# A change to a kernel

A Trainium2 kernel in raw Bass. Each change is traced through the code before it is run; then its result is given, and at the end why.

## The inputs

From the reference program:

~~~python
kernel_name = 'mk_early_fusion_d1_tok_img1024_r4_e7c503'
~~~

The reference program's inputs, by name, type and shape:

~~~text
x: float32 [32, 3, 224, 224]
txt: float32 [32, 128, 256]
L0_tok_W: float32 [256, 588]
L0_tok_b: float32 [256]
L0_attn_scale1: float32 [256]
L0_attn_scale2: float32 [256]
L0_attn_gamma: float32 [256]
L0_attn_qkv_w: float32 [768, 256]
L0_attn_proj_w: float32 [256, 256]
L0_attn_proj_b: float32 [256]
L0_attn_conv1_w: float32 [512, 256]
L0_attn_conv1_b: float32 [512]
L0_attn_conv2_w: float32 [256, 512]
L0_attn_conv2_b: float32 [256]
L0_ffn_W_fc: float32 [1024, 256]
L0_ffn_ln_w: float32 [1024]
L0_ffn_ln_b: float32 [1024]
L0_ffn_W_proj: float32 [256, 1024]
~~~

## The kernel

This version passes the check below. Parts that the changes do not touch are left out, as marked.

~~~python
import numpy as np
from contextlib import ExitStack
import concourse.bass as bass
from concourse import mybir
P = 128
BATCHES = 32
GRID, PATCH, CHANNELS = 16, 14, 3
PATCHES = GRID * GRID
PIXELS = CHANNELS * PATCH * PATCH
TEXT = 128
TOKENS = PATCHES + TEXT
TILES = TOKENS // P
IMAGE_TILES = PATCHES // P
DIM = 256
GROUPS = DIM // P
HEADS, HEAD = 16, 16
GROUP_HEADS = P // HEAD
HIDDEN = 512
HIDDEN_TILES = HIDDEN // P
WIDE = 1024
WIDE_TILES = WIDE // P
PAIRS = WIDE_TILES // 2
FULL = PIXELS // P
REST = PIXELS - FULL * P
LN_EPS = 1e-5
RMS_EPS = 1e-6
WEIGHT_SCALE = 64.0
KV_SCALE = 1.0 / 64
Q_SCALE = 16384.0
OUT_SCALE = 8.0
GELU_SCALE = 16.0
ATTN_SCALE = OUT_SCALE * WEIGHT_SCALE
MLP_SCALE = GELU_SCALE * WEIGHT_SCALE
RMS_FACTOR = (DIM ** 0.5 + RMS_EPS) / DIM ** 0.5
DEN_EPS = 1e-6 * Q_SCALE * KV_SCALE
FIRST_LOOPED, LAST_LOOPED = 4, 29
def build(nc, image, text, tok_w, tok_b, columns, rows, qkv_w, proj_w, conv1_w, conv2_w, fc_w,
          ffn_w, out):
    fp32, fp16, bf16 = mybir.dt.float32, mybir.dt.float16, mybir.dt.bfloat16
    ALU, ACT, AX = mybir.AluOpType, mybir.ActivationFunctionType, mybir.AxisListType
    out_v = out.rearrange("b (t p) e -> b p t e", p=P)
    ctx = ExitStack()
    with ctx:
        def sb(name, shape, dt=fp32):
            return ctx.enter_context(nc.sbuf_tensor(name, shape, dt))
        def sem(name):
            return ctx.enter_context(nc.semaphore(name))
        tok_hi, tok_lo = (sb(f"tok_{s}", [P, FULL + 1, DIM], fp16) for s in ("hi", "lo"))
        qkv_hi, qkv_lo = (sb(f"qkv_{s}", [P, GROUPS, 3 * DIM], fp16) for s in ("hi", "lo"))
        proj_hi, proj_lo = (sb(f"proj_{s}", [P, GROUPS, DIM], fp16) for s in ("hi", "lo"))
        conv1_hi, conv1_lo = (sb(f"conv1_{s}", [P, GROUPS, HIDDEN], fp16) for s in ("hi", "lo"))
        conv2_hi, conv2_lo = (sb(f"conv2_{s}", [P, HIDDEN_TILES, DIM], fp16) for s in ("hi", "lo"))
# ... lines 53 to 69 left out
        rows_all = sb("rows_all", [P, 3 * DIM])
        gamma_all, proj_b_all, conv2_b_all = (rows_all[:, n * DIM:(n + 1) * DIM] for n in range(3))
        tok_raw = sb("tok_raw", [P, FULL + 1, DIM])
        qkv_raw = sb("qkv_raw", [P, GROUPS, 3 * DIM])
        proj_raw = sb("proj_raw", [P, GROUPS, DIM])
        bias_rest = sb("bias_rest", [P, DIM])
        bias_part = sb("bias_part", [P, DIM], bf16)
        absolute_sum = sb("absolute_sum", [P, 2])
        ones_f = sb("ones_f", [P, P])
        threshold = sb("threshold", [P, 2, 3])
        pixels = [sb(f"pixels{p}", [P, FULL + 1, PATCHES]) for p in range(2)]
        pixels_hi, pixels_lo = (sb(f"pixels_{s}", [P, FULL + 1, PATCHES], fp16) for s in ("hi", "lo"))
        h = [sb(f"h{p}", [P, TILES, DIM]) for p in range(2)]
# ... lines 83 to 89 left out
        aT_hi, aT_lo = (sb(f"aT_{s}", [P, GROUPS, TOKENS], fp16) for s in ("hi", "lo"))
# ... lines 91 to 95 left out
        q_hi, q_lo = (sb(f"q_{s}", [P, GROUPS, TOKENS], fp16) for s in ("hi", "lo"))
        kv = sb("kv", [P, GROUPS, P + GROUP_HEADS])
        kv_hi, kv_lo = (sb(f"kv_{s}", [P, GROUPS, P + GROUP_HEADS], fp16) for s in ("hi", "lo"))
# ... lines 99 to 101 left out
        readT_hi, readT_lo = (sb(f"readT_{s}", [P, GROUPS, TOKENS], fp16) for s in ("hi", "lo"))
        x1 = sb("x1", [P, TILES, DIM])
        unread1 = sb("unread1", [P, TILES, DIM], bf16)
        squares1 = sb("squares1", [P, TILES])
        rms = sb("rms", [P, TILES])
# ... lines 107 to 109 left out
        xT_hi, xT_lo = (sb(f"xT_{s}", [P, GROUPS, TOKENS], fp16) for s in ("hi", "lo"))
        hid = sb("hid", [P, HIDDEN_TILES, TOKENS])
        hid_hi, hid_lo = (sb(f"hid_{s}", [P, HIDDEN_TILES, TOKENS], fp16) for s in ("hi", "lo"))
        h2 = sb("h2", [P, TILES, DIM])
        h2s = [sb(f"h2s{p}", [P, TILES, DIM]) for p in range(2)]
        stats2 = sb("stats2", [P, TILES, 6])
        mv2 = sb("mv2", [P, TILES, 2])
        var2 = sb("var2", [P, TILES])
        rstd2 = sb("rstd2", [P, TILES])
        hn = sb("hn", [P, TILES, DIM])
        hT_hi, hT_lo = (sb(f"hT_{s}", [P, GROUPS, TOKENS], fp16) for s in ("hi", "lo"))
        g = sb("g", [P, WIDE_TILES, TOKENS])
        g_square = sb("g_square", [P, WIDE_TILES, TOKENS])
        g_part, square_part = (sb(f"{s}_part", [P, 2, TOKENS]) for s in ("g", "square"))
        g_total, square_total = (sb(f"{s}_total", [P, TOKENS]) for s in ("g", "square"))
        g_mean = sb("g_mean", [P, TILES])
        g_minus_mean = sb("g_minus_mean", [P, TILES])
        g_square_mean = sb("g_square_mean", [P, TILES])
        g_mean_square = sb("g_mean_square", [P, TILES])
        g_var = sb("g_var", [P, TILES])
        g_rstd = sb("g_rstd", [P, TILES])
        gw_hi, gw_lo = (sb(f"gw_{s}", [P, WIDE_TILES, TOKENS], fp16) for s in ("hi", "lo"))
# ... lines 132 to 135 left out
        RAW = GROUPS * WIDE
# ... lines 137 to 140 left out
        unread_abs = [x[:, 0:RAW] for x in (gw_hi_flat, gw_lo_flat)]
        below = gw_hi_flat[:, 0:RAW]
        hid_flat = hid[:, :, :].rearrange("p n f -> p (n f)")
        ln_b_wide, ln_w_wide = (x[:, 0:WIDE].rearrange("p (n f) -> p n f", n=WIDE_TILES) for x in (hid_flat, fc_raw))
        BANK = 512
        A, B, C, D = (ctx.enter_context(nc.psum_tensor(f"pair_{s}", [P, 2 * BANK], fp32)) for s in "ABCD")
        def by_token(pair):
            return pair[:, 0:TILES * DIM].rearrange("p (t e) -> p t e", t=TILES)
        def by_channel(pair):
            return pair[:, :].rearrange("p (g n) -> p g n", g=2)[:, :, 0:TOKENS]
# ... lines 151 to 157 left out
        ND = P + GROUP_HEADS
# ... lines 159 to 164 left out
        sums_ps = C[:, BANK + DIM:BANK + DIM + 2 * TILES]
# ... lines 166 to 185 left out
        pe_sums = sem("pe_sums")
# ... lines 187 to 190 left out
        act_g, act_g_square = ([sem(f"act_{s}{j}") for j in range(PAIRS)] for s in ("g", "g_square"))
# ... lines 192 to 206 left out
        pool_g_part, pool_square_part = ([None] + [sem(f"pool_{s}_part{j}") for j in range(1, PAIRS)]
                                         for s in ("g", "square"))
        pool_g_total, pool_square_total = (sem(f"pool_{s}_total") for s in ("g", "square"))
        def reached(engine, semaphore, count):
            if not isinstance(count, int) or count > 0:
                engine.wait_ge(semaphore, count)
        class Step:
            def __init__(self, pair, parity):
                self.looped = not isinstance(pair, int)
                step = 2 * pair + parity
                self.parity = parity
                self.embed, self.attn, self.mlp, self.ffn, self.fetch = (
                    step + d if self.looped or 0 <= step + d < BATCHES else None
                    for d in (1, 0, -1, -2, 2))
                if self.looped:
                    self.pair = pair
                else:
                    self.pair = step // 2
        def run(engine, body, ahead=None):
            for step in range(-1, FIRST_LOOPED):
                if ahead and step in ahead:
                    ahead[step]()
                body(Step(step // 2, step % 2))
            with engine.Fori(FIRST_LOOPED // 2, (LAST_LOOPED + 1) // 2) as pair:
                for parity in range(2):
                    body(Step(pair, parity))
            for step in range(LAST_LOOPED + 1, BATCHES + 2):
                body(Step(step // 2, step % 2))
        block = ctx.enter_context(nc.Block())
        @block.sync
        def _(sp):
            def fetch_pixels(parity, b):
                sp.dma_start(pixels[parity][:, 0:FULL, :],
                             image[b, 0:FULL * P, :].rearrange("(n p) f -> p n f", p=P)
                             ).then_inc(pixels_loaded[parity], 16)
                sp.dma_start(pixels[parity][0:REST, FULL, :],
                             image[b, FULL * P:PIXELS, :]).then_inc(pixels_loaded[parity], 16)
            sp.dma_start(tok_raw[:, 0:FULL, :], tok_w[0:FULL * P, :].rearrange("(n p) f -> p n f", p=P)
                         ).then_inc(tok_loaded, 16)
            sp.wait_ge(ones_row_set, 1)
            sp.dma_start(tok_raw[0:REST, FULL, :], tok_w[FULL * P:PIXELS, :]).then_inc(tok_loaded, 16)
            sp.dma_start(tok_raw[REST:REST + 1, FULL, :], tok_b[None, :]).then_inc(tok_loaded, 16)
            fetch_pixels(0, 0)
            fetch_pixels(1, 1)
            sp.dma_start(fc_raw.rearrange("p (n f) -> p n f", n=GROUPS),
                         fc_w.rearrange("(n p) f -> p n f", p=P)).then_inc(fc_loaded, 16)
            sp.dma_start(ffn_raw.rearrange("p (n f) -> p n f", n=WIDE_TILES),
                         ffn_w.rearrange("(n p) f -> p n f", p=P)).then_inc(ffn_loaded, 16)
            def body(s):
                if s.embed is not None:
                    p = 1 - s.parity
                    reached(sp, dve_hx, s.embed - 1)
                    sp.dma_start(h[p][:, IMAGE_TILES, :], text[s.embed, :, :]).then_inc(text_loaded[p], 16)
                if s.fetch is not None and not (isinstance(s.fetch, int) and s.fetch < 2):
                    reached(sp, act_pixels, s.fetch - 1)
                    reached(sp, dve_pixels, s.fetch - 1)
                    fetch_pixels(s.parity, s.fetch)
                if s.ffn is not None:
                    for t in range(TILES):
                        reached(sp, dve_result[t], s.ffn + 1)
                    sp.dma_start(out_v[s.ffn, :, :, :], result[s.parity][:, :, :]).then_inc(stored[s.parity], 16)
            run(sp, body)
            for p in range(2):
                sp.wait_ge(stored[p], 16 * (BATCHES // 2))
        @block.gpsimd
        def _(pool):
            G = nc.gpsimd
# ... lines 274 to 277 left out
            G.memset(attn_scale[:, :], ATTN_SCALE)
            G.memset(ones_f[:, :], 1.0)
            G.memset(ones_bf[:, :], 1.0)
            G.memset(attn_bias[:, :], 0.0)
            G.memset(v[:, :, :, P:P + 1], 1.0).then_inc(pool_chain, 1)
            pool.wait_ge(pool_chain, 1)
            G.affine_select(out=identity[:, :], in_=identity[:, :], compare_op=ALU.not_equal, fill=1.0,
# ... lines 285 to 291 left out
            G.tensor_copy(block_mask[:, :, :], head_mask[:, :, None].to_broadcast([P, GROUP_HEADS, HEAD])
                          ).then_inc(setup_done, 1)
            def power(dst, src, n, done):
                return G.tensor_tensor(dst, src, minus_half[:, 0:n], ALU.pow).then_inc(done, 1)
            def body(s):
                def add_pair(src, part, done, ready, j):
                    b = s.ffn
                    reached(pool, ready[j], b + 1)
                    if j == 1:
                        reached(pool, ready[0], b + 1)
                        first = src[:, 0:2, :]
                    else:
                        reached(pool, done[j - 1], b + 1)
                        first = part[:, :, :]
                    G.tensor_tensor(part[:, :, :], first, src[:, 2 * j:2 * j + 2, :], ALU.add).then_inc(done[j], 1)
                def add_halves(part, total, parts_done, done):
                    b = s.ffn
                    reached(pool, parts_done[PAIRS - 1], b + 1)
                    reached(pool, pe_sums, b)
                    G.tensor_tensor(total[:, :], part[:, 0, :], part[:, 1, :], ALU.add).then_inc(done, 1)
                def add_g(j):
                    if j == 1:
                        reached(pool, pool_g_total, s.ffn)
                    add_pair(g, g_part, pool_g_part, act_g, j)
                def add_square(j):
                    if j == 1:
                        reached(pool, pool_square_total, s.ffn)
                    add_pair(g_square, square_part, pool_square_part, act_g_square, j)
# ... lines 320 to 322 left out
                if s.mlp is not None:
                    b = s.mlp
                    reached(pool, dve_mv2, b + 1)
                    G.tensor_tensor(var2[:, :], mv2[:, :, 1], eps[:, 0:TILES], ALU.add).then_inc(pool_var2, 1)
                    reached(pool, pool_var2, b + 1)
                    reached(pool, dve_hn, b)
# ... lines 329 to 336 left out
                    reached(pool, dve_mv1, b + 1)
                    reached(pool, dve_a, b)
                    power(rstd1[:, 0:TILES], mv1[:, :, 1], TILES, pool_rstd1)
                if s.ffn is not None:
                    add_square(3)
                    add_halves(square_part, square_total, pool_square_part, pool_square_total)
                if s.embed is not None:
                    b, p = s.embed, 1 - s.parity
                    G.tensor_tensor(var1[:, :], mv1[:, :, 1], eps[:, 0:TILES], ALU.add).then_inc(pool_var1, 1)
                    reached(pool, pool_var1, b + 1)
                    power(rstd1[:, TILES:2 * TILES], var1[:, :], TILES, pool_rstd1_eps)
# ... lines 348 to 356 left out
                    G.tensor_tensor(ratio[p][:, :], ratio_part[:, TILES:2 * TILES], attn_scale[:, 0:TILES],
                                    ALU.mult).then_inc(pool_ratio, 1)
                if s.ffn is not None:
                    b = s.ffn
                    reached(pool, dve_g_means, b + 1)
                    G.tensor_tensor(g_mean_square[:, :], g_mean[:, :], g_mean[:, :], ALU.mult).then_inc(pool_g_mean_square, 1)
                    reached(pool, pool_g_mean_square, b + 1)
                    G.tensor_tensor(g_var[:, :], g_square_mean[:, :], g_mean_square[:, :],
                                    ALU.subtract).then_inc(pool_g_var, 1)
                    reached(pool, pool_g_var, b + 1)
                    for t in range(TILES):
                        reached(pool, dve_result[t], b)
                    power(g_rstd[:, :], g_var[:, :], TILES, pool_g_rstd)
                if s.attn is not None:
                    b = s.attn
                    reached(pool, act_squares1, b + 1)
                    reached(pool, dve_xn, b)
                    power(rms[:, :], squares1[:, :], TILES, pool_rms)
                if s.mlp is not None:
                    b = s.mlp
                    reached(pool, dve_h2, b + 1)
# ... lines 378 to 387 left out
            def shift_known():
                pool.wait_ge(shift_ready, 1)
            run(pool, body, {1: shift_known})
        @block.vector
        def _(dve):
            V = nc.vector
            links = [0]
            def link(ins):
                links[0] += 1
                ins.then_inc(setup_chain, 1)
                dve.wait_ge(setup_chain, links[0])
            def split(hi, lo, src):
                link(V.tensor_copy(hi, src))
                link(V.tensor_tensor(lo, src, hi, ALU.subtract))
# ... lines 402 to 404 left out
            def embedding_weights():
                dve.wait_ge(tok_loaded, 16 * 3)
                link(V.tensor_scalar(tok_raw[:, :, :], tok_raw[:, :, :], WEIGHT_SCALE, None, ALU.mult))
                split(tok_hi[:, :, :], tok_lo[:, :, :], tok_raw[:, :, :])
                V.memset(spacer[:, :], 0.0).then_inc(tok_ready, 1)
                dve.wait_ge(columns_loaded, 16)
                dve.wait_ge(qkv_loaded, 16)
                for i in range(GROUPS):
                    last = V.tensor_scalar(qkv_raw[:, i, :], qkv_raw[:, i, :], scale1_cols[:, i:i + 1],
# ... lines 414 to 464 left out
                dve.wait_ge(pe_shift, 1)
                V.tensor_copy(ln_weight_sum[:, :], D[:, DIM:2 * DIM])
                V.tensor_copy(ln_shift[:, :], D[:, 0:DIM]).then_inc(shift_ready, 1)
            def body(s):
                def low(dst, ps, hi, b, ready, war, war_count, done):
                    reached(dve, ready, b + 1)
                    reached(dve, war, war_count)
                    V.tensor_tensor(dst, ps, hi, ALU.subtract).then_inc(done, 1)
                def split_g(j):
                    b = s.ffn
                    reached(dve, act_g[j], b + 1)
                    reached(dve, pe_ffn[TILES - 1], b)
                    for n in (2 * j, 2 * j + 1):
                        last = V.tensor_scalar(gw_hi[:, n, :], g[:, n, :], ln_w_cols[:, n:n + 1], None, ALU.mult)
                    last.then_inc(dve_gw_hi[j], 1)
                    reached(dve, dve_gw_hi[j], b + 1)
                    for n in (2 * j, 2 * j + 1):
                        last = V.scalar_tensor_tensor(gw_lo[:, n, :], g[:, n, :], ln_w_cols[:, n:n + 1], gw_hi[:, n, :],
                                                      ALU.mult, ALU.subtract)
                    last.then_inc(dve_gw[j], 1)
                def means():
                    b = s.ffn
                    reached(dve, pe_sums, b + 1)
                    reached(dve, pool_g_var, b)
                    V.tensor_scalar(g_mean[:, :], sums_ps[:, 0:TILES], 1.0 / WIDE, None, ALU.mult)
                    V.tensor_scalar(g_minus_mean[:, :], sums_ps[:, 0:TILES], -1.0 / WIDE, None, ALU.mult)
                    V.tensor_scalar(g_square_mean[:, :], sums_ps[:, TILES:2 * TILES], 1.0 / WIDE, LN_EPS,
                                    ALU.mult, ALU.add).then_inc(dve_g_means, 1)
                    reached(dve, dve_g_means, b + 1)
                def centre(t):
                    b = s.ffn
                    reached(dve, pe_ffn[t], b + 1)
                    reached(dve, dve_result[t], b)
                    V.scalar_tensor_tensor(centred[:, t, :], ln_weight_sum[:, :], g_minus_mean[:, t:t + 1],
                                           ffn_ps[t], ALU.mult, ALU.add).then_inc(dve_centred[t], 1)
                def finish(t):
                    b, p = s.ffn, s.parity
                    reached(dve, dve_centred[t], b + 1)
                    reached(dve, pool_g_rstd, b + 1)
                    if t == 0:
                        reached(dve, pool_h2s, b + 1)
                        if s.looped:
                            dve.wait_ge(stored[p], 16 * (s.pair - 1))
                        elif s.pair > 1:
                            dve.wait_ge(stored[p], 16 * (s.pair - 1))
                    V.scalar_tensor_tensor(result[p][:, t, :], centred[:, t, :], g_rstd[:, t:t + 1], h2s[p][:, t, :],
                                           ALU.mult, ALU.add).then_inc(dve_result[t], 1)
                if s.embed is not None:
                    b, p = s.embed, 1 - s.parity
                    reached(dve, act_pixels, b + 1)
                    reached(dve, pe_tok, b)
                    V.tensor_tensor(pixels_lo[:, :, :], pixels[p][:, :, :], pixels_hi[:, :, :],
                                    ALU.subtract).then_inc(dve_pixels, 1)
                if s.attn is not None:
                    b = s.attn
                    reached(dve, act_k01, b + 1)
# ... lines 521 to 550 left out
                if s.attn is not None:
# ... lines 552 to 563 left out
                    reached(dve, dve_kv_hi, b + 1)
                    V.tensor_tensor(kv_lo[:, :, :], kv[:, :, :], kv_hi[:, :, :], ALU.subtract).then_inc(dve_kv, 1)
                if s.ffn is not None:
                    split_g(0)
# ... lines 568 to 581 left out
                    for t in range(TILES):
                        last = V.bn_aggr(mv2[:, t, :], stats2[:, t, :])
                    last.then_inc(dve_mv2, 1)
                if s.ffn is not None:
                    split_g(2)
                if s.attn is not None:
                    b = s.attn
                    reached(dve, pe_read, b + 1)
# ... lines 590 to 598 left out
                            read_ps[:, n, :, 0:P].rearrange("p t (a c) -> p t a c", c=HEAD),
                            z[:, n, :, :][:, :, :, None].to_broadcast([P, TILES, GROUP_HEADS, HEAD]), ALU.mult)
                    last.then_inc(dve_read, 1)
                if s.mlp is not None:
                    b = s.mlp
                    reached(dve, pool_rstd2, b + 1)
                    reached(dve, pe_hT, b)
                    for t in range(TILES):
                        last = V.tensor_scalar(hn[:, t, :], h2[:, t, :], mv2[:, t, 0:1], rstd2[:, t:t + 1],
                                               ALU.subtract, ALU.mult)
                    last.then_inc(dve_hn, 1)
                if s.ffn is not None:
                    split_g(3)
                if s.embed is not None:
                    b, p = s.embed, 1 - s.parity
                    reached(dve, act_h, b + 1)
                    dve.wait_ge(text_loaded[p], 16 * (s.pair + 1 if s.parity == 0 else s.pair + 2))
                    for t in range(TILES):
                        last = V.bn_stats(stats1[:, t, :], h[p][:, t, :])
# ... lines 618 to 631 left out
                        last = V.tensor_scalar(a[p][:, t, :], h[p][:, t, :], mv1[:, t, 0:1], rstd1[:, t:t + 1],
                                               ALU.subtract, ALU.mult)
                    last.then_inc(dve_a, 1)
                if s.attn is not None:
                    b, p = s.attn, s.parity
                    reached(dve, pe_attn, b + 1)
                    reached(dve, pool_ratio, b + 1)
                    reached(dve, act_squares1, b)
                    for t in range(TILES):
                        last = V.scalar_tensor_tensor(x1[:, t, :], a[p][:, t, :], ratio[p][:, t:t + 1],
                                                      attn_ps[:, t, :], ALU.mult, ALU.add)
                    last.then_inc(dve_x1, 1)
                if s.ffn is not None:
                    means()
                    centre(0)
                if s.embed is not None:
                    low(aT_lo[:, :, :], aT_ps, aT_hi[:, :, :], s.embed, act_aT, pe_q, s.embed, dve_aT)
                if s.attn is not None:
                    b, p = s.attn, s.parity
                    reached(dve, dve_x1, b + 1)
                    reached(dve, pool_hxb, b)
                    V.scalar_tensor_tensor(hx[:, :, :], x1[:, :, :], 1.0 / ATTN_SCALE, h[p][:, :, :], ALU.mult,
                                           ALU.add).then_inc(dve_hx, 1)
                if s.ffn is not None:
                    centre(1)
                    centre(2)
                if s.attn is not None:
                    b = s.attn
                    reached(dve, pool_rms, b + 1)
                    reached(dve, pe_xT, b)
                    for t in range(TILES):
                        last = V.tensor_scalar(xn[:, t, :], x1[:, t, :], rms[:, t:t + 1], DIM ** 0.5, ALU.mult, ALU.mult)
                    last.then_inc(dve_xn, 1)
                if s.ffn is not None:
                    for t in range(TILES):
                        finish(t)
            run(dve, body, {-1: embedding_weights, 0: attention_weights, 1: mlp_weights})
        @block.scalar
        def _(act):
            S = nc.scalar
            act.dma_start(cols_all[:, :], columns).then_inc(columns_loaded, 16)
            act.dma_start(qkv_raw[:, :, :], qkv_w.rearrange("(n p) f -> p n f", p=P)).then_inc(qkv_loaded, 16)
            act.dma_start(rows_all[:, :], rows.to_broadcast([P, 3 * DIM])).then_inc(rows_loaded, 16)
            act.dma_start(proj_raw[:, :, :], proj_w.rearrange("(n p) f -> p n f", p=P)).then_inc(proj_loaded, 16)
            act.dma_start(conv1_raw, conv1_w.rearrange("(n p) f -> p n f", p=P)).then_inc(conv1_loaded, 16)
            act.dma_start(conv2_raw, conv2_w.rearrange("(n p) f -> p n f", p=P)).then_inc(conv2_loaded, 16)
            def absolute_sums():
                act.wait_ge(fc_loaded, 16)
                act.wait_ge(ffn_loaded, 16)
                for n, raw in enumerate((fc_raw, ffn_raw)):
                    last = S.activation(unread_abs[n], raw, ACT.Abs, accum_out=absolute_sum[:, n:n + 1])
                last.then_inc(absolute_summed, 1)
                act.wait_ge(columns_loaded, 16)
            def body(s):
                def high(dst, ps, b, ready, war, war_count, done):
                    reached(act, ready, b + 1)
                    reached(act, war, war_count)
                    S.activation(dst, ps, ACT.Copy).then_inc(done, 1)
                def gelu(j):
                    b = s.ffn
                    reached(act, pe_g[j], b + 1)
                    reached(act, dve_gw[j], b)
                    reached(act, act_g_square[j], b)
                    reached(act, pool_g_part[max(j, 1)], b)
                    S.activation(g[:, 2 * j:2 * j + 2, :], g_ps[j], ACT.Gelu).then_inc(act_g[j], 1)
                def square(j):
                    b = s.ffn
                    reached(act, act_g[j], b + 1)
                    reached(act, pool_square_part[max(j, 1)], b)
                    S.activation(g_square[:, 2 * j:2 * j + 2, :], g[:, 2 * j:2 * j + 2, :],
                                 ACT.Square).then_inc(act_g_square[j], 1)
                if s.embed is not None:
                    b, p = s.embed, 1 - s.parity
                    act.wait_ge(pixels_loaded[p], 32 * (s.pair + 1 if s.parity == 0 else s.pair + 2))
                    reached(act, pe_tok, b)
                    S.activation(pixels_hi[:, :, :], pixels[p][:, :, :], ACT.Copy).then_inc(act_pixels, 1)
                if s.attn is not None:
                    b = s.attn
                    reached(act, pe_kv01, b + 1)
                    reached(act, act_k, b)
                    S.activation(k_square[:, 0:2, :], kv01_ps[:, :, 0:DIM], ACT.Square,
                                 scale=1.0 / WEIGHT_SCALE).then_inc(act_k01, 1)
                    reached(act, pe_kv2, b + 1)
                    S.activation(k_square[:, 2, :], kv2_ps[:, 0:DIM], ACT.Square,
                                 scale=1.0 / WEIGHT_SCALE).then_inc(act_k2, 1)
                if s.mlp is not None:
                    high(xT_hi[:, :, :], xT_ps, s.mlp, pe_xT, pe_hid23, s.mlp, act_xT)
# ... lines 719 to 755 left out
                                 ).then_inc(act_h, 1)
                if s.attn is not None:
                    high(readT_hi[:, :, :], readT_ps, s.attn, pe_readT, pe_attn, s.attn, act_readT)
                if s.embed is not None:
                    high(aT_hi[:, :, :], aT_ps, s.embed, pe_aT, pe_q, s.embed, act_aT)
                if s.attn is not None:
                    b = s.attn
                    reached(act, dve_x1, b + 1)
                    reached(act, pool_rms, b)
                    for t in range(TILES):
                        last = S.activation(unread1[:, t, :], x1[:, t, :], ACT.Square, accum_out=squares1[:, t:t + 1])
                    last.then_inc(act_squares1, 1)
            run(act, body, {0: absolute_sums})
        @block.tensor
        def _(pe):
            T = nc.tensor
            def ahead_of_embedding():
                pe.wait_ge(tok_ready, 1)
            def ahead_of_attention():
                pe.wait_ge(setup_done, 1)
                pe.wait_ge(absolute_summed, 1)
                T.matmul(D[:, 0:2], ones_f[:, :], absolute_sum[:, :], start=True, stop=True).then_inc(pe_absolute, 1)
                pe.wait_ge(qkv_ready, 1)
            def ahead_of_mlp():
                pe.wait_ge(ternary_ready, 1)
                pe.wait_ge(dve_readT, 1)
                for n in range(WIDE_TILES):
                    last = T.matmul(D[:, 0:DIM], ln_b_wide[:, n, :], ffn_q32[:, n, :], start=n == 0,
                                    stop=n == WIDE_TILES - 1)
                for n in range(WIDE_TILES):
                    last = T.matmul(D[:, DIM:2 * DIM], ln_w_wide[:, n, :], ffn_q32[:, n, :], start=n == 0,
                                    stop=n == WIDE_TILES - 1)
                last.then_inc(pe_shift, 1)
            def three(dst, pairs, bias=None):
                products = []
                for (s_hi, s_lo), (m_hi, m_lo) in pairs:
                    products += [(s_hi, m_hi), (s_hi, m_lo), (s_lo, m_hi)]
                if bias is not None:
                    products.append((ones_bf[:, :], bias))
                for n, (stationary, mov) in enumerate(products):
                    last = T.matmul(dst, stationary, mov, start=n == 0, stop=n == len(products) - 1)
                return last
            def tile(x, c, t):
                return x[:, c, t * P:(t + 1) * P]
            def turn(ps, src):
                for c in range(GROUPS):
                    for t in range(TILES):
                        last = T.transpose(ps[:, c, t * P:(t + 1) * P], src[:, t, c * P:(c + 1) * P], identity[:, :])
                return last
            def body(s):
                def keys_values(t, ps):
                    return three(ps, [((tile(aT_hi, c, t), tile(aT_lo, c, t)),
                                             (qkv_hi[:, c, DIM:], qkv_lo[:, c, DIM:])) for c in range(GROUPS)])
                def wide(j):
                    for half in range(2):
                        w = slice((2 * j + half) * P, (2 * j + half + 1) * P)
                        n = 0
                        for c in range(GROUPS):
                            for part in (hT_hi, hT_lo):
                                last = T.matmul(g_ps[j][:, half, :], fc_q[:, c, w], part[:, c, :], start=n == 0, stop=n == 3)
                                n += 1
                    last.then_inc(pe_g[j], 1)
                def narrow(t):
                    n = 0
                    for w in range(WIDE_TILES):
                        if t == 0 and w % 2 == 0:
                            reached(pe, dve_gw[w // 2], s.ffn + 1)
                        for part in (gw_hi, gw_lo):
                            last = T.matmul(ffn_ps[t], tile(part, w, t), ffn_q[:, w, :], start=n == 0,
                                            stop=n == 2 * WIDE_TILES - 1)
                            n += 1
                    last.then_inc(pe_ffn[t], 1)
                def sums():
                    reached(pe, pool_g_total, s.ffn + 1)
                    reached(pe, pool_square_total, s.ffn + 1)
                    for n, total in enumerate((g_total, square_total)):
                        for t in range(TILES):
                            at = n * TILES + t
                            last = T.matmul(sums_ps[:, at:at + 1], total[:, t * P:(t + 1) * P], ones_f[:, 0:1],
                                            start=True, stop=True)
                    last.then_inc(pe_sums, 1)
                if s.attn is not None:
                    b = s.attn
# ... lines 839 to 968 left out
                                     [((tile(readT_hi, c, t), tile(readT_lo, c, t)), (proj_hi[:, c, :], proj_lo[:, c, :]))
                                      for c in range(GROUPS)], bias=attn_bias[:, :])
                    last.then_inc(pe_attn, 1)
                if s.ffn is not None:
                    sums()
                if s.embed is not None:
                    b, p = s.embed, 1 - s.parity
                    reached(pe, dve_a, b + 1)
# ... lines 977 to 982 left out
                    if s.attn is not None:
                        reached(pe, dve_readT, s.attn + 1)
                    narrow(2)
            run(pe, body, {-1: ahead_of_embedding, 0: ahead_of_attention, 1: ahead_of_mlp})
_INS = ["image", "text", "tok_w", "tok_b", "columns", "rows", "qkv_w", "proj_w", "conv1_w", "conv2_w",
        "fc_w", "ffn_w"]
def kernel(x, txt, L0_tok_W, L0_tok_b, L0_attn_scale1, L0_attn_scale2, L0_attn_gamma, L0_attn_qkv_w,
# ... lines 990 to 1004 left out
    for name, array in zip(_INS, given):
        array = np.ascontiguousarray(array)
        arrays[f"in_{name}"] = array
        args.append(nc.dram_tensor(f"in_{name}", array.shape, mybir.dt.from_np(array.dtype),
                                   kind="ExternalInput").ap())
    out = nc.dram_tensor("out", (BATCHES, TOKENS, DIM), mybir.dt.float32, kind="ExternalOutput").ap()
# ... lines 1011 to 1014 left out
~~~

## The check

Each version is built for the chip and then run in the instruction-level simulator with its race detector on. The run must end, and the outputs must be finite and agree with the reference within bounds. A version can fail by a data race, a semaphore race, a deadlock, NaN or inf, wrong values, a read of memory that it has not written, or a refusal by the build. The simulator fills memory that was never written with NaN and refuses most reads of bytes that still belong to an earlier tile. The race detector takes semaphore waits and drains, with what follows from them, as order. Queue order serves between TensorE's matmuls and transposes, except in the row-tile case below; on another engine it does not order a compute instruction's write after an earlier compute instruction's read, whatever the distance. It also counts as data races, when nothing orders them, two engines on one PSUM bank and 32-partition quadrant, reads included; two matmuls from different row tiles of one tiling mode into one bank and quadrant; and two Pool instructions in which different Q7 cores both read or both write the same 16 partitions, the cores being counted from each operand's start partition. A wait on an engine's compute instruction covers its earlier compute instructions. Most reads of SBUF or PSUM bytes last written under another tensor's name are refused, padding included.

## Change 1, to the kernel above

~~~diff
--- before.py
+++ after.py
@@ -31,6 +31,7 @@
 GELU_SCALE = 16.0
 ATTN_SCALE = OUT_SCALE * WEIGHT_SCALE
 MLP_SCALE = GELU_SCALE * WEIGHT_SCALE
+SQUARE_SCALE = 1.0 / 16
 RMS_FACTOR = (DIM ** 0.5 + RMS_EPS) / DIM ** 0.5
 DEN_EPS = 1e-6 * Q_SCALE * KV_SCALE
 FIRST_LOOPED, LAST_LOOPED = 4, 29
@@ -70,12 +71,12 @@
         rows_all = sb("rows_all", [P, 3 * DIM])
         gamma_all, proj_b_all, conv2_b_all = (rows_all[:, n * DIM:(n + 1) * DIM] for n in range(3))
         tok_raw = sb("tok_raw", [P, FULL + 1, DIM])
-        qkv_raw = sb("qkv_raw", [P, GROUPS, 3 * DIM])
         proj_raw = sb("proj_raw", [P, GROUPS, DIM])
         bias_rest = sb("bias_rest", [P, DIM])
         bias_part = sb("bias_part", [P, DIM], bf16)
         absolute_sum = sb("absolute_sum", [P, 2])
         ones_f = sb("ones_f", [P, P])
+        ones_16 = sb("ones_16", [P, 2], fp16)
         threshold = sb("threshold", [P, 2, 3])
         pixels = [sb(f"pixels{p}", [P, FULL + 1, PATCHES]) for p in range(2)]
         pixels_hi, pixels_lo = (sb(f"pixels_{s}", [P, FULL + 1, PATCHES], fp16) for s in ("hi", "lo"))
@@ -122,6 +123,7 @@
         g_square = sb("g_square", [P, WIDE_TILES, TOKENS])
         g_part, square_part = (sb(f"{s}_part", [P, 2, TOKENS]) for s in ("g", "square"))
         g_total, square_total = (sb(f"{s}_total", [P, TOKENS]) for s in ("g", "square"))
+        total_hi, total_lo = (sb(f"total_{s}", [P, 2, TOKENS], fp16) for s in ("hi", "lo"))
         g_mean = sb("g_mean", [P, TILES])
         g_minus_mean = sb("g_minus_mean", [P, TILES])
         g_square_mean = sb("g_square_mean", [P, TILES])
@@ -141,6 +143,7 @@
         unread_abs = [x[:, 0:RAW] for x in (gw_hi_flat, gw_lo_flat)]
         below = gw_hi_flat[:, 0:RAW]
         hid_flat = hid[:, :, :].rearrange("p n f -> p (n f)")
+        qkv_raw = hid_flat.rearrange("p (n f) -> p n f", n=GROUPS)
         ln_b_wide, ln_w_wide = (x[:, 0:WIDE].rearrange("p (n f) -> p n f", n=WIDE_TILES) for x in (hid_flat, fc_raw))
         BANK = 512
         A, B, C, D = (ctx.enter_context(nc.psum_tensor(f"pair_{s}", [P, 2 * BANK], fp32)) for s in "ABCD")
@@ -207,6 +210,7 @@
         pool_g_part, pool_square_part = ([None] + [sem(f"pool_{s}_part{j}") for j in range(1, PAIRS)]
                                          for s in ("g", "square"))
         pool_g_total, pool_square_total = (sem(f"pool_{s}_total") for s in ("g", "square"))
+        act_total_hi, pool_total = ([sem(f"{s}{n}") for n in range(2)] for s in ("act_total_hi", "pool_total"))
         def reached(engine, semaphore, count):
             if not isinstance(count, int) or count > 0:
                 engine.wait_ge(semaphore, count)
@@ -278,6 +282,7 @@
             G.memset(attn_scale[:, :], ATTN_SCALE)
             G.memset(ones_f[:, :], 1.0)
             G.memset(ones_bf[:, :], 1.0)
+            G.memset(ones_16[:, :], 1.0)
             G.memset(attn_bias[:, :], 0.0)
             G.memset(v[:, :, :, P:P + 1], 1.0).then_inc(pool_chain, 1)
             pool.wait_ge(pool_chain, 1)
@@ -307,8 +312,12 @@
                 def add_halves(part, total, parts_done, done):
                     b = s.ffn
                     reached(pool, parts_done[PAIRS - 1], b + 1)
-                    reached(pool, pe_sums, b)
                     G.tensor_tensor(total[:, :], part[:, 0, :], part[:, 1, :], ALU.add).then_inc(done, 1)
+                def low_total(n):
+                    b = s.ffn
+                    reached(pool, act_total_hi[n], b + 1)
+                    G.tensor_tensor(total_lo[:, n, :], (g_total, square_total)[n][:, :], total_hi[:, n, :],
+                                    ALU.subtract).then_inc(pool_total[n], 1)
                 def add_g(j):
                     if j == 1:
                         reached(pool, pool_g_total, s.ffn)
@@ -337,11 +346,6 @@
                     reached(pool, dve_mv1, b + 1)
                     reached(pool, dve_a, b)
                     power(rstd1[:, 0:TILES], mv1[:, :, 1], TILES, pool_rstd1)
-                if s.ffn is not None:
-                    add_square(3)
-                    add_halves(square_part, square_total, pool_square_part, pool_square_total)
-                if s.embed is not None:
-                    b, p = s.embed, 1 - s.parity
                     G.tensor_tensor(var1[:, :], mv1[:, :, 1], eps[:, 0:TILES], ALU.add).then_inc(pool_var1, 1)
                     reached(pool, pool_var1, b + 1)
                     power(rstd1[:, TILES:2 * TILES], var1[:, :], TILES, pool_rstd1_eps)
@@ -357,6 +361,16 @@
                     G.tensor_tensor(ratio[p][:, :], ratio_part[:, TILES:2 * TILES], attn_scale[:, 0:TILES],
                                     ALU.mult).then_inc(pool_ratio, 1)
                 if s.ffn is not None:
+                    low_total(0)
+                    add_square(3)
+                    add_halves(square_part, square_total, pool_square_part, pool_square_total)
+                    low_total(1)
+                if s.attn is not None:
+                    b = s.attn
+                    reached(pool, act_squares1, b + 1)
+                    reached(pool, dve_xn, b)
+                    power(rms[:, :], squares1[:, :], TILES, pool_rms)
+                if s.ffn is not None:
                     b = s.ffn
                     reached(pool, dve_g_means, b + 1)
                     G.tensor_tensor(g_mean_square[:, :], g_mean[:, :], g_mean[:, :], ALU.mult).then_inc(pool_g_mean_square, 1)
@@ -367,11 +381,6 @@
                     for t in range(TILES):
                         reached(pool, dve_result[t], b)
                     power(g_rstd[:, :], g_var[:, :], TILES, pool_g_rstd)
-                if s.attn is not None:
-                    b = s.attn
-                    reached(pool, act_squares1, b + 1)
-                    reached(pool, dve_xn, b)
-                    power(rms[:, :], squares1[:, :], TILES, pool_rms)
                 if s.mlp is not None:
                     b = s.mlp
                     reached(pool, dve_h2, b + 1)
@@ -407,6 +416,7 @@
                 link(V.tensor_scalar(tok_raw[:, :, :], tok_raw[:, :, :], WEIGHT_SCALE, None, ALU.mult))
                 split(tok_hi[:, :, :], tok_lo[:, :, :], tok_raw[:, :, :])
                 V.memset(spacer[:, :], 0.0).then_inc(tok_ready, 1)
+                split_pixels(0, 0)
                 dve.wait_ge(columns_loaded, 16)
                 dve.wait_ge(qkv_loaded, 16)
                 for i in range(GROUPS):
@@ -465,6 +475,11 @@
                 dve.wait_ge(pe_shift, 1)
                 V.tensor_copy(ln_weight_sum[:, :], D[:, DIM:2 * DIM])
                 V.tensor_copy(ln_shift[:, :], D[:, 0:DIM]).then_inc(shift_ready, 1)
+            def split_pixels(b, p):
+                reached(dve, act_pixels, b + 1)
+                reached(dve, pe_tok, b)
+                V.tensor_tensor(pixels_lo[:, :, :], pixels[p][:, :, :], pixels_hi[:, :, :],
+                                ALU.subtract).then_inc(dve_pixels, 1)
             def body(s):
                 def low(dst, ps, hi, b, ready, war, war_count, done):
                     reached(dve, ready, b + 1)
@@ -488,7 +503,7 @@
                     reached(dve, pool_g_var, b)
                     V.tensor_scalar(g_mean[:, :], sums_ps[:, 0:TILES], 1.0 / WIDE, None, ALU.mult)
                     V.tensor_scalar(g_minus_mean[:, :], sums_ps[:, 0:TILES], -1.0 / WIDE, None, ALU.mult)
-                    V.tensor_scalar(g_square_mean[:, :], sums_ps[:, TILES:2 * TILES], 1.0 / WIDE, LN_EPS,
+                    V.tensor_scalar(g_square_mean[:, :], sums_ps[:, TILES:2 * TILES], 1.0 / (WIDE * SQUARE_SCALE ** 2), LN_EPS,
                                     ALU.mult, ALU.add).then_inc(dve_g_means, 1)
                     reached(dve, dve_g_means, b + 1)
                 def centre(t):
@@ -509,12 +524,6 @@
                             dve.wait_ge(stored[p], 16 * (s.pair - 1))
                     V.scalar_tensor_tensor(result[p][:, t, :], centred[:, t, :], g_rstd[:, t:t + 1], h2s[p][:, t, :],
                                            ALU.mult, ALU.add).then_inc(dve_result[t], 1)
-                if s.embed is not None:
-                    b, p = s.embed, 1 - s.parity
-                    reached(dve, act_pixels, b + 1)
-                    reached(dve, pe_tok, b)
-                    V.tensor_tensor(pixels_lo[:, :, :], pixels[p][:, :, :], pixels_hi[:, :, :],
-                                    ALU.subtract).then_inc(dve_pixels, 1)
                 if s.attn is not None:
                     b = s.attn
                     reached(dve, act_k01, b + 1)
@@ -582,8 +591,6 @@
                     for t in range(TILES):
                         last = V.bn_aggr(mv2[:, t, :], stats2[:, t, :])
                     last.then_inc(dve_mv2, 1)
-                if s.ffn is not None:
-                    split_g(2)
                 if s.attn is not None:
                     b = s.attn
                     reached(dve, pe_read, b + 1)
@@ -599,15 +606,8 @@
                             read_ps[:, n, :, 0:P].rearrange("p t (a c) -> p t a c", c=HEAD),
                             z[:, n, :, :][:, :, :, None].to_broadcast([P, TILES, GROUP_HEADS, HEAD]), ALU.mult)
                     last.then_inc(dve_read, 1)
-                if s.mlp is not None:
-                    b = s.mlp
-                    reached(dve, pool_rstd2, b + 1)
-                    reached(dve, pe_hT, b)
-                    for t in range(TILES):
-                        last = V.tensor_scalar(hn[:, t, :], h2[:, t, :], mv2[:, t, 0:1], rstd2[:, t:t + 1],
-                                               ALU.subtract, ALU.mult)
-                    last.then_inc(dve_hn, 1)
-                if s.ffn is not None:
+                if s.ffn is not None:
+                    split_g(2)
                     split_g(3)
                 if s.embed is not None:
                     b, p = s.embed, 1 - s.parity
@@ -632,6 +632,14 @@
                         last = V.tensor_scalar(a[p][:, t, :], h[p][:, t, :], mv1[:, t, 0:1], rstd1[:, t:t + 1],
                                                ALU.subtract, ALU.mult)
                     last.then_inc(dve_a, 1)
+                if s.mlp is not None:
+                    b = s.mlp
+                    reached(dve, pool_rstd2, b + 1)
+                    reached(dve, pe_hT, b)
+                    for t in range(TILES):
+                        last = V.tensor_scalar(hn[:, t, :], h2[:, t, :], mv2[:, t, 0:1], rstd2[:, t:t + 1],
+                                               ALU.subtract, ALU.mult)
+                    last.then_inc(dve_hn, 1)
                 if s.attn is not None:
                     b, p = s.attn, s.parity
                     reached(dve, pe_attn, b + 1)
@@ -641,9 +649,6 @@
                         last = V.scalar_tensor_tensor(x1[:, t, :], a[p][:, t, :], ratio[p][:, t:t + 1],
                                                       attn_ps[:, t, :], ALU.mult, ALU.add)
                     last.then_inc(dve_x1, 1)
-                if s.ffn is not None:
-                    means()
-                    centre(0)
                 if s.embed is not None:
                     low(aT_lo[:, :, :], aT_ps, aT_hi[:, :, :], s.embed, act_aT, pe_q, s.embed, dve_aT)
                 if s.attn is not None:
@@ -652,9 +657,6 @@
                     reached(dve, pool_hxb, b)
                     V.scalar_tensor_tensor(hx[:, :, :], x1[:, :, :], 1.0 / ATTN_SCALE, h[p][:, :, :], ALU.mult,
                                            ALU.add).then_inc(dve_hx, 1)
-                if s.ffn is not None:
-                    centre(1)
-                    centre(2)
                 if s.attn is not None:
                     b = s.attn
                     reached(dve, pool_rms, b + 1)
@@ -662,6 +664,12 @@
                     for t in range(TILES):
                         last = V.tensor_scalar(xn[:, t, :], x1[:, t, :], rms[:, t:t + 1], DIM ** 0.5, ALU.mult, ALU.mult)
                     last.then_inc(dve_xn, 1)
+                if s.ffn is not None:
+                    means()
+                    for t in range(TILES):
+                        centre(t)
+                if s.fetch is not None:
+                    split_pixels(s.fetch, s.parity)
                 if s.ffn is not None:
                     for t in range(TILES):
                         finish(t)
@@ -694,12 +702,18 @@
                     reached(act, act_g_square[j], b)
                     reached(act, pool_g_part[max(j, 1)], b)
                     S.activation(g[:, 2 * j:2 * j + 2, :], g_ps[j], ACT.Gelu).then_inc(act_g[j], 1)
+                def high_total(n):
+                    b = s.ffn
+                    reached(act, (pool_g_total, pool_square_total)[n], b + 1)
+                    reached(act, pe_sums, b)
+                    S.activation(total_hi[:, n, :], (g_total, square_total)[n][:, :], ACT.Copy
+                                 ).then_inc(act_total_hi[n], 1)
                 def square(j):
                     b = s.ffn
                     reached(act, act_g[j], b + 1)
                     reached(act, pool_square_part[max(j, 1)], b)
                     S.activation(g_square[:, 2 * j:2 * j + 2, :], g[:, 2 * j:2 * j + 2, :],
-                                 ACT.Square).then_inc(act_g_square[j], 1)
+                                 ACT.Square, scale=SQUARE_SCALE).then_inc(act_g_square[j], 1)
                 if s.embed is not None:
                     b, p = s.embed, 1 - s.parity
                     act.wait_ge(pixels_loaded[p], 32 * (s.pair + 1 if s.parity == 0 else s.pair + 2))
@@ -756,6 +770,8 @@
                                  ).then_inc(act_h, 1)
                 if s.attn is not None:
                     high(readT_hi[:, :, :], readT_ps, s.attn, pe_readT, pe_attn, s.attn, act_readT)
+                if s.ffn is not None:
+                    high_total(0)
                 if s.embed is not None:
                     high(aT_hi[:, :, :], aT_ps, s.embed, pe_aT, pe_q, s.embed, act_aT)
                 if s.attn is not None:
@@ -765,6 +781,8 @@
                     for t in range(TILES):
                         last = S.activation(unread1[:, t, :], x1[:, t, :], ACT.Square, accum_out=squares1[:, t:t + 1])
                     last.then_inc(act_squares1, 1)
+                if s.ffn is not None:
+                    high_total(1)
             run(act, body, {0: absolute_sums})
         @block.tensor
         def _(pe):
@@ -826,13 +844,13 @@
                             n += 1
                     last.then_inc(pe_ffn[t], 1)
                 def sums():
-                    reached(pe, pool_g_total, s.ffn + 1)
-                    reached(pe, pool_square_total, s.ffn + 1)
-                    for n, total in enumerate((g_total, square_total)):
+                    for n in range(2):
+                        reached(pe, pool_total[n], s.ffn + 1)
                         for t in range(TILES):
                             at = n * TILES + t
-                            last = T.matmul(sums_ps[:, at:at + 1], total[:, t * P:(t + 1) * P], ones_f[:, 0:1],
-                                            start=True, stop=True)
+                            for part in (total_hi, total_lo):
+                                last = T.matmul(sums_ps[:, at:at + 1], tile(part, n, t), ones_16[:, 0:1],
+                                                start=part is total_hi, stop=part is total_lo)
                     last.then_inc(pe_sums, 1)
                 if s.attn is not None:
                     b = s.attn
@@ -969,8 +987,6 @@
                                      [((tile(readT_hi, c, t), tile(readT_lo, c, t)), (proj_hi[:, c, :], proj_lo[:, c, :]))
                                       for c in range(GROUPS)], bias=attn_bias[:, :])
                     last.then_inc(pe_attn, 1)
-                if s.ffn is not None:
-                    sums()
                 if s.embed is not None:
                     b, p = s.embed, 1 - s.parity
                     reached(pe, dve_a, b + 1)
@@ -983,6 +999,7 @@
                     if s.attn is not None:
                         reached(pe, dve_readT, s.attn + 1)
                     narrow(2)
+                    sums()
             run(pe, body, {-1: ahead_of_embedding, 0: ahead_of_attention, 1: ahead_of_mlp})
 _INS = ["image", "text", "tok_w", "tok_b", "columns", "rows", "qkv_w", "proj_w", "conv1_w", "conv2_w",
         "fc_w", "ffn_w"]
~~~

### Trace

1. The diff, in order.
- Constant `SQUARE_SCALE` = 1/16.
- `qkv_raw` loses its tensor; `ones_16` [128, 2] fp16 and `total_hi`/`total_lo` [128, 2, 384] fp16 are added. `qkv_raw` becomes a view of `hid_flat`.
- Semaphores `act_total_hi[0..1]`, `pool_total[0..1]`.
- Pool: memset `ones_16`; `add_halves` loses its `pe_sums` wait; new `low_total`; the embed blocks merge; square part 3 and `rms` are reordered.
- DVE: `split_pixels` is a helper, called for batch 0 in `embedding_weights` and for `s.fetch` late in each step; the square mean factor changes; `split_g(2)`, `hn`, `means` and `centre` move later.
- ACT: `high_total`; Square takes a scale; calls after `readT_hi` and at the end.
- PE: `sums` uses fp16 halves and moves behind `narrow(2)`.

2. Space and shapes. `hid` holds 4*384 = 1536 fp32 per partition and `qkv_raw` needs 2*768 = 1536, so the view fits exactly. Space falls by 6144 bytes and grows by 2*2*384*2 + 4 = 3076.

3. Does another user of `hid` meet `qkv_raw`? It is written by the ACT-queue DMA and read by DVE after `dve.wait_ge(qkv_loaded, 16)` at step -1. MLP batch 0 writes `hid` at step 1, and PE reads `ln_b_wide` only after `ternary_ready`. `qkv_ready` is waited on by PE at step 0. The writer of `ln_b_wide` is left out; no printed line puts it before the DVE read. The name of the underlying tensor is the same for all views.

4. Is `split_pixels` indexed correctly? Step -1: parity 1, fetch 1, so buffer 1. Step 0: fetch 2, buffer 0. Step 4 (looped): fetch 6, buffer 0. Step 29: fetch 31, buffer 1. Step 30: fetch would be 32, hence None. With the early call for batch 0, batches 0 to 31 are each split once, in order. The function is bound before `run` calls the helper.

5. Can the early split deadlock? At the end of step k DVE waits for `act_pixels` >= k+3, made at the head of ACT step k+1. ACT must first finish step k. Its last new waits are `pool_square_total` and the previous `pe_sums`; `act_squares1` needs `dve_x1`, issued earlier on DVE. None needs `finish`, which follows on DVE. The ACT head also needs `pe_tok` >= k+2, from PE step k, whose `dve_pixels` came at the end of DVE step k-1. At step -1, ACT passes `absolute_sums` on DMA waits alone. That path moves.

6. Pixel overwrite: SP fetches f after `act_pixels` and `dve_pixels` reach f-1, meaning batch f-2, the old owner of the slot, is read. ACT's `pixels_loaded` wait precedes `act_pixels`, so later increments are ordered behind it. PE's tok lines are left out, its wait on `dve_pixels` among them.

7. Totals chain. `g_total` -> ACT `high_total(0)` waits `pool_g_total` >= b+1 -> Pool `low_total(0)` waits `act_total_hi[0]` -> PE waits `pool_total[0]`. The same holds for n = 1. Overwrite of `total_hi`: ACT waits `pe_sums` >= b, which covers the PE reads, and PE had waited on Pool's read. `total_lo`: Pool gets the same order through `act_total_hi[n]`.

8. Removing the `pe_sums` wait from `add_halves`: is `g_total` overwritten under a reader? PE no longer reads it. ACT's read is behind `act_total_hi[0]`, already waited on by Pool. Pool's own read in `low_total(0)` needs more than queue order: afterwards Pool waits `parts_done[3]`, whose add was issued behind that read, and such a wait covers it. For `square_total`, the later wait on `pool_g_mean_square` covers `low_total(1)`.

9. Cycle check around Pool. ACT `high_total(1)` follows squares1 and needs `pool_square_total`, which Pool makes after `low_total(0)`; that needs ACT `high_total(0)`, earlier on ACT. Then `rms`, then `g_means`. DVE issues xn (needs `pool_rms`) before `means`, so moving `rms` ahead of the g block is required and was done. `sums` needs `pool_total[1]`, with aT and attention ahead of it on PE. No loop in the printed lines. The calls producing `pool_g_total` are left out; the old order needed them before `g_means`.

10. The merged Pool block later uses `ratio[p]`, and the removed line set `p`. The block's head is left out (body), as is whether `p` is set there.

11. Operand legality and values. fp16 [128,128] stationary, fp16 [128,1] moving, fp32 PSUM output; each column starts on the hi part and stops on lo, with no other group open between. The `ones_16` memset precedes `setup_done`, which PE awaits. The Trainium skill's PSUM page says GpSimd cannot touch PSUM: `low_total` uses SBUF only. Squares shrink by 1/256, and 1/(1024/256) = 1/4 applied to a sum of g²/256 restores sum/1024, with `LN_EPS` still true scale. Hi and lo halves keep about 22 bits.

12. DVE `hn` now follows `a`. Needed: `pool_rstd2`, early on Pool. Its reads of `h2` and `mv2` are covered by the later wait `reached(dve, dve_x1, b + 1)`, since x1 is issued behind it. Could some stage before `act_h` need this step's hT? xT conversion runs a step after xn (`s.mlp`); the hT lines on PE, ACT and DVE are left out (body), so a same-step hT ahead of `act_h` would hang. Nothing printed shows one.

13. `means` and all `centre` calls now come behind aT_lo, hx and xn. Does PE's next step overwrite `sums_ps` (C bank 1) or `ffn_ps` while DVE reads? Formerly a PE wait on `dve_aT` covered `means` and `centre(0)`, and one on `dve_xn` covered all centres; now neither does. The waits before next-step writes are left out. `dve_centred[t]` is a per-tile semaphore that PE could wait on directly. Within this step, `means` waits `pe_sums`, behind `narrow(2)`, so PE has finished the ffn group.

14. Other covers: `x1` is rewritten after xn's read; `finish` waits `dve_centred`, issued behind xn. `g_minus_mean` is read by centre, and the same wait covers it before the next `means`.

15. Weighing. Every new printed chain closes. The riskiest new access is Pool's rewrite of `g_total`, closed by `reached(pool, parts_done[PAIRS - 1], b + 1)` and by `low_total`'s `act_total_hi` wait. Residual risks lie in unseen lines: a bank race in C after moved reads, then a hang through `hn`. The forecast is a pass with moderate confidence.

Verdict before the run: it passes the check (chance of passing: 64 in 100).

### Result

The version passed the check.

## Why change 1 passed

A near version deadlocked:

~~~text
DeadlockException: Deadlock detected!
simulate(): machine quiescent with 8 timeline(s) still parked — deadlock:
  Core 0: DVE waits for PL, PL waits for DVE.
  The program has branches, so an instruction said to be still to come may never run.
  Core 0: DVE is stuck at I-1130 (EventSemaphore, just before kernel.py:664): pool_rms (Sem225) is 2 and must be >= 3. PL I-315 (TensorTensor, kernel.py:300) would add 1, but comes 4 instructions after I-308, where PL is stuck; 5 more instructions would add to it.
[cut]
~~~

From that version to this one:

~~~diff
--- before.py
+++ after.py
@@ -366,4 +366,10 @@
                     add_halves(square_part, square_total, pool_square_part, pool_square_total)
                     low_total(1)
+                if s.attn is not None:
+                    b = s.attn
+                    reached(pool, act_squares1, b + 1)
+                    reached(pool, dve_xn, b)
+                    power(rms[:, :], squares1[:, :], TILES, pool_rms)
+                if s.ffn is not None:
                     b = s.ffn
                     reached(pool, dve_g_means, b + 1)
@@ -376,9 +382,4 @@
                         reached(pool, dve_result[t], b)
                     power(g_rstd[:, :], g_var[:, :], TILES, pool_g_rstd)
-                if s.attn is not None:
-                    b = s.attn
-                    reached(pool, act_squares1, b + 1)
-                    reached(pool, dve_xn, b)
-                    power(rms[:, :], squares1[:, :], TILES, pool_rms)
                 if s.mlp is not None:
                     b = s.mlp
~~~

The tightest place is the mutual order of Pool and DVE. DVE now issues `xn` first, behind `reached(dve, pool_rms, b + 1)`, and only then `means()`, which increments `dve_g_means`. Pool must therefore issue `power(rms[:, :], squares1[:, :], TILES, pool_rms)` before it stops at `reached(pool, dve_g_means, b + 1)`. This version does so. The rule comes from the code: each queue meets its waits in program order.

The near version kept the `rms` block behind the `g_rstd` block. The message has DVE parked with `pool_rms` at 2, needing 3: the wait for `attn` batch 2. That is step 2, the first with an `ffn` batch (0), so the first in which Pool meets `dve_g_means`. I-315, whose increment is missing, stands 4 instructions after I-308, where Pool is stuck. I-308 is likely the `dve_g_means` wait; the printed text does not name its semaphore. Steps 0 and 1 have no `ffn`, which accounts for the value 2.

Moved ahead, the block needs `act_squares1`, which follows `dve_x1`, and `dve_xn` of the previous batch. DVE reaches both without `means()`, so the cycle is open.

On a chip. No chip run of this version is shown, and a pass in the simulator leaves that open.

The trace in hindsight. Step 9 decided it: it states that `rms` must precede the g block because `xn` stands before `means`, which is the near version's cycle. Steps 3, 6, 10, 12 and 13 rest partly on left-out lines. Under the checker, the pass settles the `qkv_raw` view on `hid`, the setting of `p` in the merged Pool block, a hang through `hn`, and the bank overwrite in C after the moved `means` and `centre` reads. Step 15 ranked the rewrite of `g_total` as the riskiest access; it closes as stated, but the order of `rms` was the tighter place.

To carry over. When a consumer block is moved later on one engine, list the waits now ahead of it and check that the other engine issues their increments before it waits for that block's result. Run this for the first step in which all the blocks are active.
